# A change to a kernel

A Trainium2 kernel in Tile for eight cores. Each change is traced through the code before it is run; then its result is given, and at the end why.

## The inputs

From the reference program:

~~~python
kernel_name = 'mk_adj_resnorm_d4_adj_r2_6e0825'
~~~

The reference program's inputs, by name, type and shape, before any split over the cores:

~~~text
x: bfloat16 [8, 1024, 64]
adj: bfloat16 [1024, 1024]
L0_gnn_H: bfloat16 [1024, 64]
L0_gnn_W: bfloat16 [64, 64]
L0_gnn_W_ind: bfloat16 [64, 64]
L0_gnn_a_node: bfloat16 [64]
L0_gnn_a_gn: bfloat16 [64]
L0_gnn_a_ge: bfloat16 [64]
L0_gnn_fcW: bfloat16 [64, 128]
L0_gnn_fcb: bfloat16 [128]
L0_gnn_av: bfloat16 [128]
L1_gnn_Wh: bfloat16 [8, 64, 128]
L1_gnn_bh: bfloat16 [8, 128]
L1_gnn_W_out: bfloat16 [1024, 64]
L1_gnn_b_out: bfloat16 [64]
L2_gnn_intervention_value: bfloat16 [1, 64]
L2_gnn_W1: bfloat16 [64, 128]
L2_gnn_b1: bfloat16 [64]
L2_gnn_W2: bfloat16 [64, 64]
L2_gnn_b2: bfloat16 [64]
L3_gnn_W: bfloat16 [64, 64]
L3_gnn_a: bfloat16 [128]
~~~

## The kernel

This version passes the check below. Parts that the changes do not touch are left out, as marked.

~~~python
import numpy as np
import ml_dtypes
import concourse.bass as bass
import concourse.tile as tile
from concourse import mybir
F32 = mybir.dt.float32
BF = mybir.dt.bfloat16
ACT = mybir.ActivationFunctionType
ALU = mybir.AluOpType
AX = mybir.AxisListType
_N_CORES = 8
_GROUPS = [list(range(8))]
_SLOTS = 12
_NEG = -1.0e30
def input_shard_spec():
    return {"x": (("core_a", "core_b", "hbm"), None, None)}
def _windows():
    w = (1.0 + np.arange(1024)) ** -0.5
    w = w / w.mean()
    p = np.clip(0.00390625 * w[:, None] * w[None, :], 0.0, 1.0)
    np.fill_diagonal(p, 1.0)
    pg = np.stack([1.0 - np.prod(1.0 - p[g * 64:(g + 1) * 64], axis=0) for g in range(16)])
# ... lines 23 to 34 left out
    off = np.concatenate([[0], np.cumsum(nb)]) * 128
    return ([int(v) for v in nb], [int(v) for v in nbg], lo.tolist(), wid.tolist(),
            [int(v) for v in top], [int(v) for v in off[:-1]], int(off[-1]))
_NB, _NBG, _LO, _WID, _TOP, _OFF, _SLT = _windows()
_WMAX = max(128, max(max(w) for w in _WID[:4]))
_OKN = 651
_ALL = 127.5
def _constants():
    idx = np.arange(128)
    tri = np.tile(np.triu(np.ones((64, 64), np.float32)), (2, 1))
# ... lines 45 to 49 left out
    iota = np.tile(np.arange(256, dtype=np.float32), (128, 1))
# ... lines 51 to 55 left out
    for k, v in parts.items():
        offs[k] = (n, n + v.shape[1])
        cols.append(v)
        n += v.shape[1]
    return np.ascontiguousarray(np.concatenate(cols, 1)), offs
def kernel(tc, ins, outs):
    _emit(tc, ins, outs, None)
def _emit(tc, ins, outs, dbg):
    nc = tc.nc
    V, S, G, T = nc.vector, nc.scalar, nc.gpsimd, nc.tensor
    def mm(out, lhsT, rhs, start=True, stop=True):
        return T.matmul(out, lhsT, rhs, start=start, stop=stop, skip_group_check=True)
    from contextlib import ExitStack
    with ExitStack() as ctx:
        cp = ctx.enter_context(tc.sbuf_pool(name="consts", bufs=1))
        wp = ctx.enter_context(tc.sbuf_pool(name="work", bufs=1))
        rp = ctx.enter_context(tc.sbuf_pool(name="rot", bufs=2))
        pp = ctx.enter_context(tc.psum_pool(name="psum", bufs=1))
        def pa(name):
            return pp.tile([128, 1024], F32, name=name, tag="A", bufs=2)
        def pb(shape, name, dt=F32):
            return pp.tile(shape, dt, name=name, tag="B", bufs=3)
        def pc_(shape, name, dt=F32):
            return pp.tile(shape, dt, name=name, tag="C", bufs=1)
        home = {}
        def sb(shape, name, dt=BF, tag=None, pool=wp):
            tag = tag or name
            return home.setdefault(tag, pool).tile(shape, dt, name=name, tag=tag)
        def cb(shape, name, dt=BF, tag=None):
            return sb(shape, name, dt, tag, cp)
        S.preload_act_table_set("exp_and_others")
        cnp, coff = _constants()
        cst_d = nc.inline_tensor(cnp.astype(ml_dtypes.bfloat16), name="kconst")
        cst = cb([128, cnp.shape[1]], "cst")
        def cc(k, p0=0, p1=128):
            a, b = coff[k]
            return cst[p0:p1, a:b]
        def load(shape, name, src, eng=None, dt=BF):
            t_ = cb(shape, name, dt)
            (eng or nc.sync).dma_start(out=t_[:], in_=src)
            return t_
        col = lambda k: ins[k][:].rearrange("(p o) -> p o", o=1)
        row = lambda k: ins[k][:].rearrange("(o f) -> o f", o=1).to_broadcast([128, 64])
# ... lines 99 to 122 left out
        lod = nc.inline_tensor(np.tile(np.concatenate([np.array(_LO, np.float32).T.reshape(-1),
# ... lines 124 to 130 left out
        adjT = cb([128, 8, 1024], "adjT")
        QQ = cb([128, 8, 2, 8, 64], "QQ")
        for mt in range(8):
            nc.sync.dma_start_transpose(out=adjT[:, mt, :], in_=ins["adj"][:, mt * 128:(mt + 1) * 128])
        rep_d = nc.inline_tensor(np.tile(np.eye(64), (1, 8)).astype(ml_dtypes.bfloat16), name="krep")
        for hf in range(2):
            r = slice(64 - hf * 64, 128 - hf * 64)
            nc.sync.dma_start(out=QQ[r, :, hf, :, :].rearrange("p t h j -> p t (h j)"),
                              in_=rep_d[:, :][:, None, :].to_broadcast([64, 8, 512]))
        bo = load([128, 64], "bo", row("L1_gnn_b_out"), nc.gpsimd)
        iv = load([64, 1], "iv", ins["L2_gnn_intervention_value"][0, :].rearrange("(p o) -> p o", o=1), nc.gpsimd)
        W1 = load([64, 128], "W1", ins["L2_gnn_W1"][:, :], nc.gpsimd)
        W2 = cb([64, 2, 64], "W2")
        nc.gpsimd.dma_start(out=W2[:, 0, :], in_=ins["L2_gnn_W2"][:, :])
        b1 = cb([128, 1], "b1")
        nc.gpsimd.dma_start(out=b1[0:64, :], in_=col("L2_gnn_b1"))
        nc.gpsimd.dma_start(out=b1[64:128, :], in_=col("L2_gnn_b1"))
        b2 = load([64, 1], "b2", col("L2_gnn_b2"), nc.gpsimd)
        b2B = load([128, 64], "b2B", row("L2_gnn_b2"), nc.gpsimd)
        W3 = load([64, 64], "W3", ins["L3_gnn_W"][:, :], nc.gpsimd)
        a3 = load([64, 2], "a3", ins["L3_gnn_a"][:].rearrange("(o p) -> p o", p=64), nc.gpsimd)
        ones = cb([128, 128], "ones")
        G.memset(ones[:], 1.0)
        okt = cb([128, _OKN], "okt")
        okn = [0]
        def okay(src, op, val, eng=None):
            sh = list(src.shape)
            n = int(np.prod(sh[1:]))
            o = okt[0:sh[0], okn[0]:okn[0] + n]
            if len(sh) == 3:
                o = o.rearrange("p (a b) -> p a b", a=sh[1])
            elif len(sh) == 4:
                o = o.rearrange("p (a b c) -> p a b c", a=sh[1], b=sh[2])
            (eng or G).tensor_scalar(o, src, val, None, op)
            okn[0] += n
        navc = cb([128, 1], "navc")
        V.tensor_scalar(navc[:], fca[:, 1:2], -1.0, None, ALU.mult)
        fcbf = cb([128, 1], "fcbf", F32)
        V.tensor_copy(fcbf[:], fca[:, 0:1])
        pidx4 = cb([128, 1], "pidx4", F32)
        V.tensor_scalar(pidx4[:], cc("pidx"), 4.0, None, ALU.add)
        eps = cb([128, 1], "eps", F32)
        V.memset(eps[:], 1e-5)
        def layernorm(pre, outs_, parts=2, ordered=False):
            n = 8 // parts
            for i in range(parts):
                c = slice(i * n, i * n + n)
                st = rp.tile([128, n, 6], F32, name="ln_st", tag="ln_st")
                ag = rp.tile([128, n, 2], F32, name="ln_ag", tag="ln_ag")
                for t in range(n):
                    V.bn_stats(st[:, t, :], pre[:, i * n + t, :])
                for t in range(n):
                    V.bn_aggr(ag[:, t, :], st[:, t, :])
                lnv = rp.tile([128, n], F32, name="ln_ln", tag="ln_ln")
                with tc.issue_after(rstd_i.ins) if ordered and i else ExitStack():
                    S.activation(lnv[:], ag[:, :, 1], ACT.Ln, bias=eps[:])
                rstd = rp.tile([128, n], F32, name="ln_rstd", tag="ln_rstd")
                rstd_i = S.activation(rstd[:], lnv[:], ACT.Exp, scale=-0.5)
                cent = rp.tile([128, n, 64], F32, name="ln_cent", tag="ln_cent")
                V.tensor_tensor(cent[:], pre[:, c, :], ag[:, :, 0:1].to_broadcast([128, n, 64]), ALU.subtract)
                for eng, o in outs_:
                    eng.tensor_tensor(o[:, c, :], cent[:], rstd[:, :, None].to_broadcast([128, n, 64]), ALU.mult)
        ps = pb([64, 1024], "ps_xT", BF)
        for t in range(8):
            T.transpose(ps[:, t * 128:(t + 1) * 128], xn[:, t, :], I128)
        xT = cb([64, 1024], "xT")
        S.activation(xT[:], ps[:], ACT.Copy)
        maskN = cb([128, 8, 2, 64], "maskN")
        V.tensor_scalar(maskN[:, :, 0, :], Hn[:], 0.0, None, ALU.is_gt)
        V.tensor_copy(maskN[:, :, 1, :], maskN[:, :, 0, :])
        ps = pb([128, 512], "ps_mT", BF)
        for t in range(8):
            T.transpose(ps[(t // 4) * 64:(t // 4) * 64 + 64, (t % 4) * 128:(t % 4) * 128 + 128], maskN[:, t, 0, :], I128)
        maskP = cb([128, 512], "maskP")
        V.tensor_copy(maskP[:], ps[:])
        ps = pb([64, 64], "ps_wt", BF)
        T.transpose(ps[:], Wx[:, 0:64], I64)
        WT = cb([64, 64], "WT")
        V.tensor_copy(WT[:], ps[:])
        ps = pb([64, 2], "ps_wa")
        mm(ps[:], WT[:], avec[:])
        V.tensor_copy(Wx[:, 64:66], ps[:])
        bg = tc.high_priority(-4000)
        bg.__enter__()
        pct = pc_([128, 8, 16], "ps_cnt")
        for t in range(8):
            for mt in range(8):
                mm(pct[:, mt, t * 2:t * 2 + 2], adjN[:, t, mt * 128:(mt + 1) * 128], cc("half"))
        mem = sb([128, 8, 16], "mem")
        V.tensor_scalar(mem[:], pct[:], 1.0, None, ALU.min)
        prk_ = pc_([128, 8, 16], "ps_rank")
        for mt in range(8):
            mm(prk_[:, mt, :], cc("triu"), mem[:, mt, :], start=mt == 0, stop=False)
        for mt in range(7):
            mm(prk_[:, mt + 1:8, :], ones[:], mem[:, mt:mt + 1, :].to_broadcast([128, 7 - mt, 16]), start=False)
        key = sb([128, 8, 16], "rkey", F32)
        V.tensor_tensor(key[:], prk_[:], mem[:], ALU.mult)
        V.tensor_tensor(key[:], key[:], lot[:, 0:128].rearrange("p (a g) -> p a g", g=16), ALU.subtract)
        kl = sb([128, 8, 8, 2], "kl")
        V.tensor_copy(kl[:].rearrange("p t m g -> p m t g"), key[:].rearrange("p m (t g) -> p m t g", g=2))
        iotaW = cb([128, _WMAX, 16], "iotaW")
        G.tensor_copy(iotaW[:], cc("iota")[:, 1:_WMAX + 1][:, :, None].to_broadcast([128, _WMAX, 16]))
        LN = cb([128, 2, _SLT], "LN")
        negc = cb([128, 1], "negc", F32)
        V.memset(negc[:], _NEG)
        for t in range(8):
            for hf in range(2):
# ... lines 238 to 242 left out
        def selectors(t):
            W = max(_WID[t])
            if t < 4:
# ... lines 246 to 250 left out
                Sel[t] = [[sel[:, 0:_WID[t][mt], 2 * mt + hf] for hf in range(2)] for mt in range(8)]
                return
            sel = cb([128, sum(_WID[t]), 2], f"sel{t}")
            sl = []
            o = 0
            for mt in range(8):
                W = _WID[t][mt]
# ... lines 258 to 276 left out
        we = sb([128, 8], "we", F32)
        S.activation(we[:].rearrange("p (a t) -> p a t", a=2), sl0[:], ACT.Exp)
        hN = cb([128, 8, 65], "hN")
        S.activation(hN[:].rearrange("p (a t) f -> p a t f", a=2)[:, :, :, 0:64], phv[:, :, :, 0:64], ACT.Copy)
# ... lines 281 to 290 left out
        for hf in range(2):
            r = slice(hf * 64, hf * 64 + 64)
            mm(pcum[r, :], tri[r, :], maskP[r, :])
        rden = sb([128, 1], "rden", F32)
# ... lines 295 to 298 left out
        ex = sb([128, 64], "ex", F32)
        S.activation(ex[:], aggn[:, 1, :], ACT.Exp)
        yN = cb([128, 8, 65], "yN")
        S.activation(yN[:, :, 0:64], psy[:], ACT.Copy)
        G.memset(yN[:, :, 64:65], 1.0)
        keyP = cb([128, 512], "keyP")
        V.tensor_tensor(keyP[:], pcum[:], maskP[:], ALU.mult)
        V.tensor_scalar(ex[:], ex[:], 1.0, -1.0, ALU.min, ALU.add)
        heN = sb([128, 64], "heN")
        V.tensor_tensor(heN[:], ex[:], aggn[:, 1, :], ALU.max)
# ... lines 309 to 320 left out
        t1 = sb([128, 128], "t1")
        S.activation(t1[:], pst[:], ACT.Tanh, bias=fcbf[:])
        OHs = cb([128, 4, 512], "OHs")
        for k in range(3):
# ... lines 325 to 327 left out
        wb = gw[:, 1:2]
        S.activation(wb, pse[:], ACT.Exp)
        pcn = pa("ps_cumN")
        pcnv = pcn[:].rearrange("p (a c) -> p a c", a=2)[:, :, 0:256].rearrange("p a (t e) -> p a t e", t=4)
        for t in range(8):
            r = slice((t // 4) * 64, (t // 4) * 64 + 64)
            mm(pcnv[:, t // 4, t % 4, :], maskP[r, (t % 4) * 128:(t % 4) * 128 + 128], tri[r, :])
        keyN = cb([128, 8, 66], "keyN")
        V.tensor_tensor(keyN[:, :, 0:64].rearrange("p (a t) e -> p a t e", a=2), pcnv,
                        maskN[:, :, 0, :].rearrange("p (a t) e -> p a t e", a=2), ALU.mult)
        rem = sb([128, 8], "rem")
        V.tensor_scalar(rem[:].rearrange("p (a t) -> p a t", a=2), pcnv[:, :, :, 63], 3.0, 0.0, ALU.subtract, ALU.max)
        pbs = pb([128, 8], "ps_base")
        mm(pbs[:], cc("tris"), rem[:])
# ... lines 342 to 371 left out
        bg.__enter__()
        g1, g2 = tc.issue_after(dve_gate.ins), tc.issue_after(pe_gate.ins)
        g1.__enter__()
        g2.__enter__()
# ... lines 376 to 383 left out
        V.tensor_tensor(W0[:], WhT[:, :, None, :].to_broadcast([128, 8, 2, 64]),
                        WhT[:, :, 63:64, None].to_broadcast([128, 8, 2, 64]), ALU.subtract)
        Wb = sb([128, 8, 2, 64], "Wb", BF, "G2")
        V.tensor_copy(Wb[:], W0[:])
# ... lines 388 to 401 left out
        B2 = cb([128, 8, 64], "B2")
        S.activation(B2[:], ps[:], ACT.Copy, scale=0.01)
        def gather(out, t, lhs, bk, swap=False):
            started = set()
            for mt in range(8):
                W = _WID[t][mt]
                for hf in range(2):
                    lo = _LO[2 * t + hf][mt]
                    x0, x1_ = max(lo, bk * 512), min(lo + W, bk * 512 + 512)
                    if x0 < x1_:
                        o = (64 - hf * 64) if swap else hf * 64
                        mm(out[o:o + 64, x0 - bk * 512:x1_ - bk * 512], lhs(mt, hf),
                           Sel[t][mt][hf][:, x0 - lo:x1_ - lo], start=hf not in started, stop=False)
                        started.add(hf)
        def neg(t):
            for bk in range((_NB[t] + 3) // 4):
                pn = pc_([128, 512], "ps_N")
                gather(pn, t, lambda mt, hf: adjT[:, mt, t * 128 + hf * 64:t * 128 + hf * 64 + 64], bk, True)
                for hf in range(2):
                    r = slice(64 - hf * 64, 128 - hf * 64)
                    n = min(_TOP[2 * t + hf] - bk * 512, 512)
                    o = _OFF[t] + bk * 512
                    if n > 0:
                        S.activation(LN[r, hf, o:o + n], pn[r, 0:n], ACT.Identity, scale=-_NEG, bias=negc[r, :])
        for t in (0, 1, 4, 5):
            neg(t)
# ... lines 428 to 433 left out
        for hf in range(2):
            r = slice(hf * 64, hf * 64 + 64)
            mm(plv[:, hf, :, 0:3], I128, hN[:, hf * 4:hf * 4 + 4, 64:65].to_broadcast([128, 4, 3]), stop=False)
            for t in range(4):
                mm(plv[:, hf, t, 3:4], OHn[:, :, hf * 4 + t], hN[:, hf * 4 + t, 64:65], start=False, stop=False)
        for t in range(4):
            for k in range(4):
                for hf in range(2):
                    r = slice(hf * 64, hf * 64 + 64)
                    mm(pgw[:, hf, t, k, :], OHs[r, k, t * 128:(t + 1) * 128], gw[r, :], start=False)
        betaf = sb([128, 8, 4], "betaf", F32)
        beta = sb([128, 8, 4], "beta")
        S.activation(betaf[:].rearrange("p (a t) k -> p a t k", a=2), plv, ACT.Tanh, scale=0.5)
        V.tensor_scalar(beta[:], betaf[:], 0.5, 0.5, ALU.mult, ALU.add)
        U = cb([128, 8, 65, 4], "U")
# ... lines 449 to 452 left out
        for t2 in range(4):
            pD = pa("ps_D")
            pDv = pD[:].rearrange("p (a b k f) -> p a b k f", a=2, b=2, k=4)
            for a in range(2):
                t = t2 * 2 + a
                r = slice((t // 4) * 64, (t // 4) * 64 + 64)
                mm(pDv[:, a, 0, 0:3, :], I128, hN[:, t:t + 1, 0:64].to_broadcast([128, 3, 64]), stop=False)
                mm(pDv[:, a, 0, 3, :], OHn[:, :, t], hN[:, t, 0:64], start=False, stop=False)
                for k in range(4):
                    mm(pDv[:, a, :, k, :], OHs[r, k, (t % 4) * 128:(t % 4) * 128 + 128],
                       aggn[r, :, :].rearrange("p a f -> p (a f)"), start=False)
            tq = slice(t2 * 2, t2 * 2 + 2)
            DA = rp.tile([128, 2, 2, 64, 4], BF, name="DA", tag="P", bufs=3)
            after = tc.issue_after(E_i[t2 - 2].ins) if t2 >= 2 else ExitStack()
            with after:
                S.activation(DA[:].rearrange("p a b f k -> p (a b) k f"), pDv.rearrange("p a b k f -> p (a b) k f"),
                             ACT.Copy)
            z = rp.tile([128, 2, 64, 4], BF, name="z", tag="z")
            V.tensor_tensor(z[:], DA[:, :, 0], beta[:, tq, None, :].to_broadcast([128, 2, 64, 4]), ALU.mult)
            V.tensor_tensor(z[:], z[:], DA[:, :, 1], ALU.add)
            E = rp.tile([128, 2, 64, 4], BF, name="E", tag="E")
# ... lines 474 to 538 left out
            pre = sb([128, 8, 64], "pre", F32, "pre")
            pre_gate = V.tensor_tensor(pre[:], pm[:], q0[:], ALU.add)
            return pre, pre_gate, q0_i
        pre, pre_gate, q0_i = pair_attention(pair, True)
# ... lines 543 to 555 left out
        def turn(a):
            for t in range(a * 4, a * 4 + 4):
                for hf in range(2):
                    r = slice(hf * 64, hf * 64 + 64)
                    g = T.transpose(ps[r, t, :], xa[r, t, :], eye[r, hf * 64:hf * 64 + 64])
            V.tensor_copy(xaX[:, a * 4:a * 4 + 4, :], ps[:, a * 4:a * 4 + 4, :])
            return g
        def query(t):
            pq = pb([128, 8, 64], "ps_q")
            for h in range(8):
                for hf in range(2):
                    r = slice(hf * 64, hf * 64 + 64)
                    mm(pq[r, h, :], A2[r, h, :], xaX[r, t, :], start=h == 0, stop=False)
            prod = rp.tile([128, 8, 64], BF, name="prod", tag="prod")
            V.tensor_tensor(prod[:], pq[:], xaX[:, t:t + 1, :].to_broadcast([128, 8, 64]), ALU.mult)
            g = mm(pq[:].rearrange("p h j -> p (h j)"), cc("cneg"), prod[:].rearrange("p h j -> p (h j)"), start=False)
            S.activation(QQ[0:64, t, 0, :, :], pq[0:64, :, :], ACT.Copy)
            V.tensor_copy(QQ[64:128, t, 1, :, :], pq[64:128, :, :])
            return g
        Vs = cb([128, _SLT // 128, 2, 64], "Vs")
        def keys(t):
            keys_x(t)
            keys_v(t)
        def keys_x(t):
            for bk in range((_NB[t] + 3) // 4):
                px = pc_([128, 512], "ps_x")
                gather(px, t, lambda mt, hf: xa[:, mt, :], bk)
                for hf in range(2):
                    r = slice(hf * 64, hf * 64 + 64)
                    n = min(_TOP[2 * t + hf] - bk * 512, 512)
                    o = _OFF[t] + bk * 512
                    if n > 0:
                        V.tensor_copy(LN[r, hf, o:o + n], px[r, 0:n])
        def keys_v(t):
            lst = [(b, hf) for b in range(_NB[t]) for hf in range(2) if b < _NBG[2 * t + hf]]
            for c in range(0, len(lst), 8):
                part = lst[c:c + 8]
                pv = pb([128, 8, 64], "ps_V")
                for i, (b, hf) in enumerate(part):
                    mm(pv[:, i, :], LN[:, hf, _OFF[t] + b * 128:_OFF[t] + (b + 1) * 128], eye[:, hf * 64:hf * 64 + 64])
                o = (_OFF[t] // 128) * 2 + c
                g = V.tensor_copy(Vs[:].rearrange("p b a f -> p (b a) f")[:, o:o + len(part), :], pv[:, 0:len(part), :])
            return g
# ... lines 599 to 615 left out
        def scores(t, u):
            pS = pa("ps_S")
            for i, (hf, b) in enumerate(u):
                q = slice(_OFF[t] + b * 128, _OFF[t] + (b + 1) * 128)
                mm(pS[:, i * 512:(i + 1) * 512], LN[:, hf, q], QQ[:, t, hf, :, :].rearrange("p h j -> p (h j)"))
            P = rp.tile([128, 1024], BF, name="P", tag="P", bufs=3)
            n = len(u) * 512
            S.activation(P[:, 0:n], pS[:, 0:n], ACT.Exp)
            return P
        def values(t, u, last, P):
            first = t not in pU
            if first:
                pU[t] = pb([128, 4, 2, 64], "ps_U")
            for i, (hf, b) in enumerate(u):
                for hp in range(4):
                    mm(pU[t][:, hp, hf, :], P[:, i * 512 + hp * 128:i * 512 + hp * 128 + 128],
                       Vs[:, _OFF[t] // 128 + b, hf, :], start=first and i == 0 and hp == 0, stop=False)
        def hidden(t):
            pu = pU.pop(t)
            V.reciprocal(rhA[:, t], pu[:, :, :, 63])
            un = rp.tile([128, 4, 2, 64], BF, name="un", tag="z")
            V.tensor_tensor(un[:], pu[:], rhA[:, t, :, :, None].to_broadcast([128, 4, 2, 64]), ALU.mult)
            pt = pb([128, 512], "ps_uT", BF)
            for hp in range(4):
                T.transpose(pt[:, hp * 128:hp * 128 + 128], un[:, hp, :, :].rearrange("p a f -> p (a f)"), I128)
            ut = rp.tile([128, 8, 64], BF, name="ut", tag="E")
            V.tensor_copy(ut[:].rearrange("p h j -> p (h j)"), pt[:])
            return t, ut
        def hidden2(t, ut):
# ... lines 645 to 650 left out
            R = rp.tile([128, 8, 2, 64], BF, name="R", tag="R", bufs=2)
# ... lines 652 to 663 left out
        HK = cb([66, 1024], "HK", BF, "OHn")
        HQ = cb([66, 1024], "HQ", BF, "OHp")
        G.memset(V2[:, :, 64:65], 1.0)
        G.memset(HK[64:66, :], 1.0)
        def out_prologue(t0, t1):
# ... lines 669 to 674 left out
            hx = rp.tile([128, n, 66], BF, name="hx", tag="prod")
# ... lines 676 to 684 left out
        def out_scores(nh, m2):
            pS = pa("ps_S2")
            cols = slice(nh * 512, nh * 512 + 512)
            for i in range(2):
                mt = 2 * m2 + i
                mm(pS[:, i * 512:i * 512 + 512], HK[:, mt * 128:(mt + 1) * 128], HQ[:, cols], stop=False)
                mm(pS[:, i * 512:i * 512 + 512], I128, negT[:, mt, cols], start=False)
            P = rp.tile([128, 2, 512], BF, name="P", tag="P", bufs=3)
            S.activation(P[:].rearrange("p a b -> p (a b)"), pS[:], ACT.Exp)
            return nh, m2, P
        pO = {}
        def out_values(nh, m2, P):
            if nh not in pO:
                pO[nh] = pb([128, 4, 65], "ps_O")
            for i in range(2):
                mt = 2 * m2 + i
                for t in range(4):
                    mm(pO[nh][:, t, :], P[:, i, t * 128:(t + 1) * 128], V2[:, mt, :],
                       start=m2 == 0 and i == 0 and t == 0, stop=mt == 7)
        def keep_warm(n):
            pw = pc_([128, 512], "ps_warm")
            for _ in range(n):
                mm(pw[:], I128, adjT[:, 0, 0:512])
# ... lines 708 to 710 left out
        def out_finish(a):
            c = slice(a * 4, a * 4 + 4)
            V.reciprocal(ro[:, c], pO[a][:, :, 64])
            V.tensor_tensor(oo[:, c, :], pO[a][:, :, 0:64], ro[:, c, None].to_broadcast([128, 4, 64]), ALU.mult)
            V.scalar_tensor_tensor(oo[:, c, :], oo[:, c, :], 0.01, oo[:, c, :], ALU.mult, ALU.max)
            V.tensor_tensor(pre1[:, c, :], oo[:, c, :], x1[:, c, :], ALU.add)
# ... lines 717 to 720 left out
        def finish_hidden():
            hidden2(*hid)
            for at, a, b in ((4, 0, 4), (6, 4, 7), (7, 7, 8)):
                if hid[0] == at:
                    out_prologue(a, b)
        for i, (t, u, last) in enumerate(units):
            P = scores(t, u)
# ... lines 728 to 762 left out
        with tc.issue_after(xa_gate.ins), tc.issue_after(xx_gate.ins):
# ... lines 764 to 800 left out
            V.tensor_copy(wa3[:], ps[:, 0:128])
        with tc.high_priority(-200), tc.issue_after(xa_gate.ins):
            kw = sb([128, 8, 16], "kw", F32, "pd_")
            G.tensor_tensor(kw[:], key[:], lot[:, 128:256].rearrange("p (a g) -> p a g", g=16), ALU.subtract)
            okay(kw[:], ALU.is_le, 0.0)
            km = sb([128, 8, 16], "km", F32, "ps_")
            G.tensor_tensor(km[:], key[:], mem[:], ALU.mult)
            G.tensor_tensor(km[:], km[:], mem[:], ALU.subtract)
            okay(km[:], ALU.is_ge, 0.0)
            okay(we[:], ALU.is_lt, 1e25)
# ... lines 811 to 827 left out
        def fill(n):
            for _ in range(n):
                mm(pbin[:, 192:508], I128, adjT[:, 0, 0:316], start=False, stop=False)
        def binary(i0, i1):
            for i in range(i0, i1):
                dd = Db[i // 8][:, (i % 8) * 128:(i % 8 + 1) * 128]
                mm(pbin[:, 0:128], dd, dd, start=i == 0, stop=i == 63)
        binary(0, 24)
        for t in range(8):
            for h2 in range(4):
                for hf in range(2):
                    o = 128 + t * 8 + h2 * 2 + hf
                    mm(pbin[:, o:o + 1], QQ[:, t, hf, 2 * h2:2 * h2 + 2, :].rearrange("p h j -> p (h j)"),
                       eye[:, hf * 64 + 63:hf * 64 + 64], start=False, stop=False)
        pre = pre1
        x2 = cb([128, 8, 64], "x2", F32)
        xb2 = cb([128, 8, 64], "xb2")
        layernorm(pre[:], [(V, xb2[:]), (G, x2[:])])
        if dbg is not None and "x2" in dbg:
            nc.sync.dma_start(out=dbg["x2"][:, :].rearrange("(t p) f -> p t f", p=128), in_=x2[:])
        x2c_i, v_i = [None], [None]
        def layer2(x2, xb2):
# ... lines 850 to 854 left out
            for step in range(3):
                ph = [pb([128, 256], "ps_h2") for _ in range(2)]
                u = rp.tile([128, 2, 2, 2, 64], BF, name="u", tag="z")
                def gathered(tiles, c, first=False, last=False):
                    for i, mt in enumerate(tiles):
                        for hf in range(2):
                            st = first if isinstance(first, bool) else first[hf]
                            mm(ph[c][hf * 64:hf * 64 + 64, :], u[:, (mt % 4) // 2, mt // 4, mt % 2, :],
                               adjT[:, mt, hf * 512 + c * 256:hf * 512 + c * 256 + 256],
                               start=st and i == 0, stop=last and i == len(tiles) - 1)
                def rectified(c):
                    hT[c] = rp.tile([128, 256], BF, name="hT", tag="E")
                    S.activation(hT[c][:], ph[c][:], ACT.Relu, bias=(b1f if step == 0 else b1e)[:])
                if step == 0:
                    pua = pa("ps_u")
                    pu = [pua[:, k * 512:k * 512 + 256].rearrange("p (t f) -> p t f", t=4) for k in range(2)]
                    for a in range(2):
                        cols = slice(a * 512, a * 512 + 512)
                        own = slice(a * 64, a * 64 + 64)
                        for t in range(a * 4, a * 4 + 4):
                            for k in range(1 + a):
                                T.transpose(ps[k * 64:k * 64 + 64, t * 128:(t + 1) * 128], xb2[:, t, :], I128)
                        fill((3, 3)[a])
                        rows = slice(0, 64 + 64 * a)
                        V.tensor_copy(vT[rows, cols], ps[rows, cols])
                        if a == 0:
# ... lines 881 to 889 left out
                        for c in range(2):
                            gathered(range(a * 4, a * 4 + 4), c, (False, a == 0), a == 1)
                            if a == 1:
                                rectified(c)
                else:
                    hs = list(hT)
                    for q in range(2):
                        pua = pa("ps_u")
                        for t in range(2):
                            for k in range(2):
                                r = slice(k * 64, k * 64 + 64)
                                mm(pua[:, k * 512 + t * 64:k * 512 + t * 64 + 64], hs[q][r, t * 128:t * 128 + 128],
                                   L2M[r, 1, :])
                        V.tensor_tensor(u[:, q], pua[:].rearrange("p (k c) -> p k c", k=2)[:, :, 0:128].rearrange(
                            "p k (t f) -> p k t f", t=2), uc[:, None, None, :].to_broadcast([128, 2, 2, 64]), ALU.add)
                        for k in range(2):
                            r = slice(k * 64, k * 64 + 64)
                            mm(ph[q][r, :], L2M[r, 0, :], hs[q][r, :], start=q == 0, stop=False)
                        for c in range(2):
                            gathered([q * 2, q * 2 + 4, q * 2 + 1, q * 2 + 5], c, q == 0 and c == 1, q == 1)
                            if q == 1:
                                rectified(c)
            pvs = [pb([128, 4, 64], "ps_v") for _ in range(2)]
            for q in range(2):
                for t in range(2):
                    for k in range(2):
                        r = slice(k * 64, k * 64 + 64)
                        v_i[0] = mm(pvs[k][:, q * 2 + t, :], hT[q][r, t * 128:t * 128 + 128], L2T[r, 2, :])
            pre = sb([128, 8, 64], "pre2", F32, "pre")
            for a in range(2):
                V.tensor_tensor(pre[:, a * 4:a * 4 + 4, :], pvs[a][:], x2c[:, a * 4:a * 4 + 4, :], ALU.add)
            return pre
        pre = layer2(x2, xb2)
        adjP = negT
        with tc.high_priority(-200), tc.issue_after(x2c_i[0].ins):
            for mt in (1, 3, 0, 2, 4, 5, 6, 7):
                G.tensor_copy(adjP[:, mt, :].rearrange("m (t p) -> m t p", t=8),
                              adjT[:, mt, :].rearrange("m (p t) -> m t p", t=8))
        with tc.issue_after(v_i[0].ins):
            binary(24, 64)
        bin_ = sb([128, 128], "bin_", F32, "pd_")
        with tc.high_priority(-100):
            V.tensor_tensor(bin_[:], pbin[:, 0:128], I128, ALU.mult)
            okay(bin_[:], ALU.is_le, 0.0)
        xb3 = cb([128, 8, 64], "xb3", BF, "maskP")
        layernorm(pre[:], [(V, xb3[:])])
        if dbg is not None and "x3" in dbg:
            d3 = sb([128, 8, 64], "d3", F32, "fc")
            V.tensor_copy(d3[:], xb3[:])
# ... lines 939 to 947 left out
        for a in range(2):
            c = slice(a * 512, a * 512 + 512)
            for t in range(a * 4, a * 4 + 4):
                T.transpose(ps[:, t * 128:(t + 1) * 128], xb3[:, t, :], I128)
# ... lines 952 to 956 left out
            if a == 0:
                S.activation(R3v[:, 0:64, :], pe1v[:, 0:64, :], ACT.Exp, scale=0.8)
            fill((0, 0)[a])
        E2 = sb([128, 8], "E2", F32)
        S.activation(E2[:].rearrange("p (a t) -> p a t", a=2), pwv[:, :, :, 64], ACT.Exp)
        S.activation(R3v[:, 64:128, :], pe1v[:, 64:128, :], ACT.Exp, scale=0.8)
        F2 = sb([128, 8], "F2", F32)
        S.activation(F2[:].rearrange("p (a t) -> p a t", a=2), pwv[:, :, :, 64], ACT.Exp, scale=0.2)
        nF2 = sb([128, 8], "nF2", F32)
        V.tensor_scalar(nF2[:], F2[:], -1.0, None, ALU.mult)
        e12 = sb([128, 2, 4, 2], "e12", F32)
        S.activation(e12[:], pwv[:, :, :, 64:66], ACT.Square)
        okay(e12[:], ALU.is_lt, 900.0)
        with tc.high_priority(-400):
            okay(rhA[:].rearrange("p t a b -> p t (a b)"), ALU.is_lt, 1e31)
            okay(rhA[:].rearrange("p t a b -> p t (a b)"), ALU.is_gt, 1e-30)
# ... lines 973 to 981 left out
        FW = sb([128, 8, 65], "FW", BF, "keyN")
# ... lines 983 to 987 left out
        x3r = sb([128, 8, 64], "x3r", F32, "fd")
        with tc.high_priority(-60):
            S.activation(x3r[:], px[:], ACT.Copy)
        pO = [pb([128, 4, 65], "ps_O3") for _ in range(2)]
# ... lines 992 to 994 left out
        for mt in (1, 3, 5, 7):
            Ps[mt] = sb([128, 1024], f"P3_{mt}", BF, {1: "pairT", 3: "R2", 5: "G1", 7: "G2"}[mt])
            S.activation(Ps[mt][:], R3[:], ACT.Relu, scale=E2[:, mt:mt + 1], bias=nF2[:, mt:mt + 1])
            if split[mt] is G:
                G.tensor_tensor(Ps[mt][:], Ps[mt][:], adjP[:, mt, :], ALU.mult)
        opened = []
        def linear(tiles):
            for m in tiles:
                for t in range(8):
                    mm(pO[t // 4][:, t % 4, :], adjP[:, m, t * 128:(t + 1) * 128], FW[:, m, :],
                       start=not opened and t % 4 == 0, stop=False)
                opened.append(m)
        linear([1, 3])
        for i, mt in enumerate(order):
            if mt not in split:
                Ps[mt] = rp.tile([128, 1024], BF, name="P3", tag="R" if mt == 6 else "P", bufs=2 if mt == 6 else 3)
                V.tensor_scalar(Ps[mt][:], R3[:], E2[:, mt:mt + 1], F2[:, mt:mt + 1], ALU.mult, ALU.max)
            if split.get(mt) is not G:
                V.tensor_tensor(Ps[mt][:], Ps[mt][:], adjP[:, mt, :], ALU.mult)
            P3v = Ps[mt][:].rearrange("m (t p) -> m t p", t=8)
            for t in range(8):
                mm(pO[t // 4][:, t % 4, :], P3v[:, t, :], Wh3[:, mt, :], start=False, stop=i == 7)
            linear(([5], [7], [], [], [], [], [], [])[i])
        assert okn[0] == _OKN, okn
        spare = sb([128, 1], "spare")
        S.activation(spare[:], pbin[:, 192:193], ACT.Copy)
        oks = sb([128, 1], "oks", F32)
        S.activation(okt[:], okt[:], ACT.Copy, accum_out=oks[:])
        okl = sb([128, 9], "okl")
        G.tensor_scalar(okl[:, 8:9], oks[:], _OKN - 0.5, None, ALU.is_gt)
        r3 = sb([128, 8], "r3", F32)
        o3 = sb([128, 8, 64], "o3", F32, "fa")
        for a in range(2):
            V.reciprocal(r3[:, a * 4:a * 4 + 4], pO[a][:, :, 64])
        V.tensor_scalar(okl[:, 0:8], r3[:], 1e20, None, ALU.is_lt)
        if dbg is not None and "ok" in dbg:
            nc.sync.dma_start(out=dbg["ok"][:, :], in_=okt[:])
        okm = sb([128, 1], "okm")
        V.tensor_reduce(okm[:], okl[:], axis=AX.X, op=ALU.min)
        pok = pbin[:, 511:512]
        mm(pok, ones[:], okm[:])
        bad = sb([128, 1], "bad", mybir.dt.int32)
        V.tensor_scalar(bad[:], pok, _ALL, None, ALU.is_lt)
        pre3 = sb([128, 8, 64], "pre3", F32, "Vs")
        e3 = sb([128, 8, 64], "e3", F32, "fb")
        q3 = sb([128, 8, 64], "q3", F32, "fc")
        for a in range(2):
            c = slice(a * 4, a * 4 + 4)
            V.tensor_tensor(o3[:, c, :], pO[a][:, :, 0:64], r3[:, c, None].to_broadcast([128, 4, 64]), ALU.mult)
            S.activation(e3[:, c, :], o3[:, c, :], ACT.Exp)
            V.scalar_tensor_tensor(q3[:, c, :], o3[:, c, :], 0.0, x3r[:, c, :], ALU.max, ALU.add)
            V.scalar_tensor_tensor(pre3[:, c, :], e3[:, c, :], 1.0, q3[:, c, :], ALU.min, ALU.add)
        def slow():
            def gat_rows(KT, hN_, D, nt, An):
                pS = pa("ps_gs")
                for c in range(2):
                    mm(pS[:, c * 512:c * 512 + 512], KT[:, nt * 128:nt * 128 + 128], KT[:, c * 512:c * 512 + 512])
                sc = sb([128, 1024], "gs_s", F32, "sel0")
                V.tensor_tensor(sc[:], pS[:], An[:, nt, :], ALU.mult)
                zz = sb([128, 1024], "gs_z", BF, "sel2")
                V.tensor_scalar(zz[:], sc[:], 0.0, -1e16, ALU.is_equal, ALU.mult)
                V.tensor_tensor(sc[:], sc[:], zz[:], ALU.add)
                return attend(sc, [hN_[:, mt, 0:D] for mt in range(8)], D)
            def attend(sc, vals, D):
                mx = sb([128, 1], "gs_m", F32)
                V.reduce_max(mx[:], sc[:], axis=AX.X)
                V.tensor_scalar(mx[:], mx[:], -1.0, None, ALU.mult)
                den = sb([128, 1], "gs_d", F32)
                Pf = rp.tile([128, 1024], BF, name="Pf", tag="P", bufs=3)
                S.activation(Pf[:], sc[:], ACT.Exp, bias=mx[:], accum_out=den[:])
                pt = pb([128, 1024], "ps_gT", BF)
                for mt in range(8):
                    T.transpose(pt[:, mt * 128:mt * 128 + 128], Pf[:, mt * 128:mt * 128 + 128], I128)
                PT = rp.tile([128, 1024], BF, name="PT", tag="P", bufs=3)
                V.tensor_copy(PT[:], pt[:])
                pn = pb([128, 128], "ps_gn")
                for mt in range(8):
                    mm(pn[:, 0:D], PT[:, mt * 128:mt * 128 + 128], vals[mt], start=mt == 0, stop=mt == 7)
                rd = sb([128, 1], "gs_r", F32)
                V.reciprocal(rd[:], den[:])
                return pn, rd
            def turned(tiles, name, tag, n=64):
                pt = pb([n, 1024], "ps_tu", BF)
                for t in range(8):
                    T.transpose(pt[:, t * 128:t * 128 + 128], tiles[t], I128)
                o = cb([n, 1024], name, BF, tag)
                V.tensor_copy(o[:], pt[:])
                return o
            def elu(dst, src, tmp):
                V.tensor_scalar(tmp, src, 0.0, None, ALU.min)
                S.activation(tmp, tmp, ACT.Exp)
                V.tensor_scalar(dst, src, 0.0, None, ALU.max)
                V.scalar_tensor_tensor(dst, tmp, -1.0, dst, ALU.add, ALU.add)
            def masked(dst, sc, mk, neg_, tmp):
                V.tensor_scalar(tmp, mk, 1.0, neg_, ALU.subtract, ALU.mult)
                V.tensor_tensor(dst, sc, mk, ALU.mult)
                V.tensor_tensor(dst, dst, tmp, ALU.add)
            def rows_of(view):
                An = cb([128, 8, 1024], "An", BF, "adjN")
                for t in range(8):
                    pt = pb([128, 1024], "ps_An", BF)
                    for mt in range(8):
                        T.transpose(pt[:, mt * 128:mt * 128 + 128], view(t, mt), I128)
                    V.tensor_copy(An[:, t, :], pt[:])
                return An
            An = rows_of(lambda t, mt: adjT[:, mt, t * 128:t * 128 + 128])
            xTs = turned([xn[:, t, :] for t in range(8)], "xTs", "xT")
# ... lines 1102 to 1117 left out
            den = sb([128, 1], "gs_d", F32)
            S.activation(tm[:], sl[:], ACT.Exp, bias=mx[0:64], accum_out=den[0:64])
            rd = sb([128, 1], "gs_r", F32)
            V.reciprocal(rd[0:64], den[0:64])
# ... lines 1122 to 1126 left out
            alT = rp.tile([128, 8, 64], BF, name="s_alT", tag="z")
# ... lines 1128 to 1139 left out
            for t in range(8):
                mm(pg_[:], alT[:, t, :], hs[:, t, 0:64], start=t == 0, stop=t == 7)
            ag = sb([64, 64], "s_ag")
            V.tensor_copy(ag[:], pg_[:])
            agf = sb([64, 64], "s_agf", F32, "gej")
            V.tensor_copy(agf[:], pg_[:])
# ... lines 1146 to 1149 left out
            V.tensor_copy(heb[:, 0, :], hef[:])
            V.tensor_copy(heb[:, 1, :], ag[:])
            pt = pb([64, 3, 128], "ps_sT", BF)
            T.transpose(pt[:, 0, 0:64], heb[:, 0, :], I64)
# ... lines 1154 to 1160 left out
            ts = sb([128, 64], "s_ts", BF, "heT")
            S.activation(ts[:], pp_[:, 0, :], ACT.Tanh, bias=fcbf[:])
            avB = sb([128, 128], "s_avB", BF, "t1")
            V.tensor_copy(avB[:], fca[:, 1:2].to_broadcast([128, 128]))
# ... lines 1165 to 1169 left out
            for e0 in range(0, 64, 16):
                pS = pa("ps_sB")
                for e in range(16):
                    ec = sb([64, 128], "s_ec", BF, "heb")
                    V.tensor_copy(ec[:], eye[0:64, e0 + e:e0 + e + 1].to_broadcast([64, 128]))
                    mm(pS[:, e * 64:e * 64 + 64], ec[:], ag[:])
                V.tensor_copy(agB[:, e0:e0 + 16, :].rearrange("p e f -> p (e f)"), pS[:])
            gs = sb([128, 8, 64], "s_g", F32, "fa")
            for t in range(8):
# ... lines 1179 to 1184 left out
                den = sb([128, 1], "gs_d", F32)
                S.activation(lc[:], lc[:], ACT.Exp, bias=mx[:], accum_out=den[:])
                rd = sb([128, 1], "gs_r", F32)
                V.reciprocal(rd[:], den[:])
                V.tensor_scalar(lc[:], lc[:], rd[:], None, ALU.mult)
                S.activation(lt[:], sg[:, 1, :], ACT.Tanh, scale=0.5, bias=hg[:, t:t + 1])
                V.tensor_scalar(lt[:], lt[:], 0.5, 0.5, ALU.mult, ALU.add)
                for c in range(4):
                    es = slice(c * 16, c * 16 + 16)
                    dm = sb([128, 2, 16, 64], "s_d", F32, "LN")
                    d, m = dm[:, 0], dm[:, 1]
                    V.tensor_tensor(d, hs[:, t:t + 1, 0:64].to_broadcast([128, 16, 64]), agB[:, es, :], ALU.subtract)
                    V.tensor_tensor(d, d, lt[:, es, None].to_broadcast([128, 16, 64]), ALU.mult)
                    V.tensor_tensor(d, d, agB[:, es, :], ALU.add)
# ... lines 1199 to 1202 left out
                    if c == 0:
                        V.tensor_copy(gs[:, t, :], gp[:])
                    else:
                        V.tensor_tensor(gs[:, t, :], gs[:, t, :], gp[:], ALU.add)
            ys = cb([128, 8, 65], "s_y", BF, "U")
# ... lines 1208 to 1212 left out
            prs = rp.tile([128, 8, 2, 64], BF, name="s_pair", tag="E")
# ... lines 1214 to 1224 left out
            xas = cb([128, 8, 64], "s_xa", BF, "xa")
            layernorm(pre_s[:], [(V, xas[:]), (G, x1s[:])])
            xT1 = turned([xas[:, t, :] for t in range(8)], "s_xT1", "xT")
            hacc = sb([128, 8, 64], "s_hacc", F32, "fa")
            V.memset(hacc[:], 0.0)
            with tc.For_i(0, 8, 1) as h:
                whs = sb([64, 128], "s_wh", BF, "t1")
                V.tensor_copy(whs[:], Wh[:, bass.ds(h, 1), :].rearrange("p o d -> p (o d)"))
# ... lines 1233 to 1265 left out
            hTo = turned([hbs[:, t, :] for t in range(8)], "s_hTo", "xT")
            pre_s = sb([128, 8, 64], "s_pre1", F32, "pre")
            for nt in range(8):
                pn, rd = gat_rows(hTo, hbs, 64, nt, An)
# ... lines 1270 to 1274 left out
            xb2s = cb([128, 8, 64], "s_xb2", BF, "xb2")
            layernorm(pre_s[:], [(V, xb2s[:]), (G, x2s[:])])
            pre_s = layer2(x2s, xb2s)
            xb3s = cb([128, 8, 64], "s_xb3", BF, "maskP")
            layernorm(pre_s[:], [(V, xb3s[:])])
            xT3 = turned([xb3s[:, t, :] for t in range(8)], "s_xT3", "xT")
            An3 = rows_of(lambda t, mt: adjT[:, mt, :].rearrange("m (p t) -> m t p", t=8)[:, t, :])
            wa2 = sb([64, 128], "s_wa2", BF, "t1")
            V.tensor_copy(wa2[:], W3T[:, 64:65].to_broadcast([64, 128]))
            w3s = rp.tile([128, 8, 64], BF, name="s_w3", tag="z")
            pw_ = pb([128, 8, 64], "ps_s4")
            for t in range(8):
                mm(pw_[:, t, :], xT3[:, t * 128:t * 128 + 128], W3T[:, 0:64])
            V.tensor_copy(w3s[:], pw_[:])
            x3v_ = xT3[:].rearrange("f (p t) -> f t p", t=8)
            pe_ = pb([128, 8], "ps_s5")
            px_ = pb([128, 8, 64], "ps_s6", BF)
            for t in range(8):
                mm(pe_[:, t:t + 1], x3v_[:, t, :], W3T[:, 65:66])
                T.transpose(px_[:, t, :], x3v_[:, t, :], I64)
            e1s = sb([128, 8], "s_e1", F32)
            V.tensor_copy(e1s[:], pe_[:])
            x3s = sb([128, 8, 64], "s_x3", F32, "fd")
            V.tensor_copy(x3s[:], px_[:])
            oS = sb([128, 8, 64], "s_o3", F32, "fa")
            for t in range(8):
                pS = pa("ps_s7")
                for c in range(2):
                    mm(pS[:, c * 512:c * 512 + 512], wa2[:], xT3[:, c * 512:c * 512 + 512])
                sc = sb([128, 1024], "s_sc3", F32, "sel0")
                V.tensor_scalar(sc[:], pS[:], e1s[:, t:t + 1], None, ALU.add)
                V.scalar_tensor_tensor(sc[:], sc[:], 0.2, sc[:], ALU.mult, ALU.max)
                m3 = sb([128, 1024], "s_m3", BF, "sel2")
                V.tensor_scalar(m3[:], An3[:, t, :], 0.0, None, ALU.is_gt)
                tm3 = sb([128, 1024], "s_tm3", F32, "LN")
                masked(sc[:], sc[:], m3[:], 9e15, tm3[:])
                pn, rd = attend(sc, [w3s[:, mt, :] for mt in range(8)], 64)
                V.tensor_scalar(oS[:, t, :], pn[:, 0:64], rd[:], None, ALU.mult)
            es_ = sb([128, 8, 64], "s_es", F32, "fb")
            elu(oS[:], oS[:], es_[:])
            V.tensor_tensor(pre3[:], oS[:], x3s[:], ALU.add)
        redo = nc.values_load(bad[0:1, 0:1], min_val=0, max_val=1)
        xo = cb([128, 512], "xo")
        with tc.If(redo > 0, preferred_fallthrough_block=False) as arm:
            slow()
            layernorm(pre3[:], [(V, xo[:].rearrange("p (t f) -> p t f", t=8))], ordered=True)
        with arm.Else():
            layernorm(pre3[:], [(V, xo[:].rearrange("p (t f) -> p t f", t=8))], ordered=True)
        if dbg is not None:
            nc.sync.dma_start(out=dbg["o"][:, :].rearrange("(p t) f -> p (t f)", p=128), in_=xo[:])
            return
        ov = outs[0][:, :, :].rearrange("r (p t) f -> p r (t f)", p=128)
        ev = [QQ[:, 2 * i:2 * i + 2].rearrange("p t a h j -> p (t a h j)").rearrange("p (r f) -> p r f", r=8)
              for i in range(2)]
        with tc.collective(replica_groups=_GROUPS, shared_outs=ev, sems=2) as cl:
            for i in range(2):
                cl.remote_dma_broadcast_einops(ev[i], xo[:, i * 256:i * 256 + 256], remote_sem=cl.sems[i],
                                               repeat="R p f -> S p R f")
            for i in range(2):
                cl.wait_inc(cl.sems[i], 16, acquire=[ev[i]])
        for i in range(2):
            nc.sync.dma_start(out=ov[:, :, i * 256:i * 256 + 256], in_=ev[i])
~~~

## The check

Each version is built for the chip and then run in the instruction-level simulator with its race detector on. The run must end, and the outputs must be finite and agree with the reference within bounds. A version can fail by a data race, a semaphore race, a deadlock, NaN or inf, wrong values, a read of memory that it has not written, or a refusal by the build. The simulator fills memory that was never written with NaN and refuses most reads of bytes that still belong to an earlier tile. Tile gives a tile its slot at its first write; tiles of one tag take their slots in the order in which the code first writes them, while other ready work may be reordered; a deadlock over slots is found when the kernel is built.

## Change 1, to the kernel above

~~~diff
--- before.py
+++ after.py
@@ -173,23 +173,29 @@
         V.memset(eps[:], 1e-5)
         def layernorm(pre, outs_, parts=2, ordered=False):
             n = 8 // parts
+            last = None
             for i in range(parts):
-                c = slice(i * n, i * n + n)
-                st = rp.tile([128, n, 6], F32, name="ln_st", tag="ln_st")
-                ag = rp.tile([128, n, 2], F32, name="ln_ag", tag="ln_ag")
-                for t in range(n):
-                    V.bn_stats(st[:, t, :], pre[:, i * n + t, :])
-                for t in range(n):
-                    V.bn_aggr(ag[:, t, :], st[:, t, :])
-                lnv = rp.tile([128, n], F32, name="ln_ln", tag="ln_ln")
-                with tc.issue_after(rstd_i.ins) if ordered and i else ExitStack():
-                    S.activation(lnv[:], ag[:, :, 1], ACT.Ln, bias=eps[:])
-                rstd = rp.tile([128, n], F32, name="ln_rstd", tag="ln_rstd")
-                rstd_i = S.activation(rstd[:], lnv[:], ACT.Exp, scale=-0.5)
-                cent = rp.tile([128, n, 64], F32, name="ln_cent", tag="ln_cent")
-                V.tensor_tensor(cent[:], pre[:, c, :], ag[:, :, 0:1].to_broadcast([128, n, 64]), ALU.subtract)
-                for eng, o in outs_:
-                    eng.tensor_tensor(o[:, c, :], cent[:], rstd[:, :, None].to_broadcast([128, n, 64]), ALU.mult)
+                cent, rstd, last = centred(pre, i * n, n, last if ordered else None)
+                scaled(cent, rstd, i * n, n, outs_)
+        def centred(pre, t0, n, after=None):
+            c = slice(t0, t0 + n)
+            st = rp.tile([128, n, 6], F32, name="ln_st", tag="ln_st")
+            ag = rp.tile([128, n, 2], F32, name="ln_ag", tag="ln_ag")
+            for t in range(n):
+                V.bn_stats(st[:, t, :], pre[:, t0 + t, :])
+            for t in range(n):
+                V.bn_aggr(ag[:, t, :], st[:, t, :])
+            lnv = rp.tile([128, n], F32, name="ln_ln", tag="ln_ln")
+            with tc.issue_after(after.ins) if after is not None else ExitStack():
+                S.activation(lnv[:], ag[:, :, 1], ACT.Ln, bias=eps[:])
+            rstd = rp.tile([128, n], F32, name="ln_rstd", tag="ln_rstd")
+            last = S.activation(rstd[:], lnv[:], ACT.Exp, scale=-0.5)
+            cent = rp.tile([128, n, 64], F32, name="ln_cent", tag="ln_cent")
+            V.tensor_tensor(cent[:], pre[:, c, :], ag[:, :, 0:1].to_broadcast([128, n, 64]), ALU.subtract)
+            return cent, rstd, last
+        def scaled(cent, rstd, t0, n, outs_):
+            for eng, o in outs_:
+                eng.tensor_tensor(o[:, t0:t0 + n, :], cent[:], rstd[:, :, None].to_broadcast([128, n, 64]), ALU.mult)
         ps = pb([64, 1024], "ps_xT", BF)
         for t in range(8):
             T.transpose(ps[:, t * 128:(t + 1) * 128], xn[:, t, :], I128)
@@ -1044,6 +1050,8 @@
             S.activation(e3[:, c, :], o3[:, c, :], ACT.Exp)
             V.scalar_tensor_tensor(q3[:, c, :], o3[:, c, :], 0.0, x3r[:, c, :], ALU.max, ALU.add)
             V.scalar_tensor_tensor(pre3[:, c, :], e3[:, c, :], 1.0, q3[:, c, :], ALU.min, ALU.add)
+            if a == 0:
+                ready = centred(pre3[:], 0, 4)
         def slow():
             def gat_rows(KT, hN_, D, nt, An):
                 pS = pa("ps_gs")
@@ -1319,7 +1327,10 @@
             slow()
             layernorm(pre3[:], [(V, xo[:].rearrange("p (t f) -> p t f", t=8))], ordered=True)
         with arm.Else():
-            layernorm(pre3[:], [(V, xo[:].rearrange("p (t f) -> p t f", t=8))], ordered=True)
+            xv = [(V, xo[:].rearrange("p (t f) -> p t f", t=8))]
+            scaled(ready[0], ready[1], 0, 4, xv)
+            rest = centred(pre3[:], 4, 4)
+            scaled(rest[0], rest[1], 4, 4, xv)
         if dbg is not None:
             nc.sync.dma_start(out=dbg["o"][:, :].rearrange("(p t) f -> p (t f)", p=128), in_=xo[:])
             return
~~~

### Trace

1. The hunks, in diff order.
   - Hunk 1 splits `layernorm` into `centred` (statistics, Ln, Exp, subtract) and `scaled` (multiply). It touches tags `ln_st`, `ln_ag`, `ln_ln`, `ln_rstd`, `ln_cent` in pool `rp` (bufs=2). The `issue_after` argument becomes `after`.
   - Hunk 2 adds `ready = centred(pre3[:], 0, 4)` inside the last fast-path loop at `a == 0`, ahead of `slow()` and of `tc.If`.
   - Hunk 3 changes the `Else` arm: it scales `ready`, then runs `centred(pre3[:], 4, 4)` and `scaled`. The `If` arm keeps `slow()` and the full `layernorm(..., ordered=True)`.

2. Refactored `layernorm`, parts=2, n=4. Trip i=0: `centred(pre, 0, 4, None)`, `c = slice(0, 4)`, `bn_stats` reads `pre[:, 0..3, :]`. Trip i=1: t0=4, `c = slice(4, 8)`, reads 4..7. The old code had `i * n + t` and `slice(i * n, i * n + n)`, which give the same numbers. `scaled` writes `o[:, 0:4, :]` and `o[:, 4:8, :]`, as before. All shapes agree: `cent` is [128,4,64] and `rstd[:, :, None]` broadcasts to it.

3. The ordering argument. With `ordered=True`, i=0 passes `None` and i=1 passes the first Exp, so the second Ln follows the first Exp on ScalarE, as in the old `if ordered and i`. With `ordered=False`, `None` goes in on both trips and `ExitStack()` is used. `last` is bound before the loop. `centred` and `scaled` are defined directly after `layernorm`, before any printed call. The names resolve.

4. Is `pre3` written before the early `centred` reads it? At a=0, `c = slice(0, 4)` and `V.scalar_tensor_tensor(pre3[:, c, :], e3[:, c, :], 1.0, q3[:, c, :], ALU.min, ALU.add)` fills tiles 0..3. `centred(pre3[:], 0, 4)` then reads exactly `pre3[:, 0:4, :]`. Tiles 4..7 come at a=1 and on the fast path are read only by `rest`, in the `Else`. No unwritten element is read. The a=1 write covers a disjoint range, and any edge drawn between it and the earlier read points forward in code order.

5. Engines at the new place. VectorE gains four `bn_stats`, four `bn_aggr` and one subtract on SBUF fp32; ScalarE gains a Ln and an Exp. Their neighbours are `S.activation(e3[:, c, :], ..., ACT.Exp)` for a=0 and a=1. Can ScalarE and VectorE wait on each other in a ring? Ln waits on `ag` from VectorE; a=1's Exp waits on `o3` from VectorE; neither VectorE input depends on the new Ln or Exp. The chain only goes forward. The Trainium skill's ScalarE page says that the back end puts a table load before each activation that needs one, so mixing Ln among Exps leaves values alone.

6. Lifetime across the branch. `ready[0]` is a `ln_cent` tile and `ready[1]` a `ln_rstd` tile, first written before the `If` and last read in the `Else` by `scaled(ready[0], ready[1], 0, 4, xv)`. Their releases depend on those readers, which come after the whole `If` arm in code order. During `slow()`, then, one of two slots of each of these two tags stays occupied. `ready`'s `ln_st`, `ln_ag` and `ln_ln` tiles have no reader past `centred`, so those slots are freed before the branch.

7. Can `slow()` deadlock with a single slot left? It calls `layernorm(pre_s[:], [(V, xas[:]), (G, x1s[:])])` first. Trip i=0: `ln_rstd` and `ln_cent` take the free slots, call them B; slots A hold `ready`. Readers of i=0's tiles are the V and G multiplies of the same trip. Trip i=1: `ln_rstd` needs a slot. Slots are taken from a pool of free ones, so it waits for B to come back after i=0's multiplies and does not need A. Those multiplies depend on `cent` and `rstd` of trip 0 only, not on anything of trip 1.
   The middle trips (calls for `xb2s`, `xb3s`) repeat this with B alone. The last, `layernorm(pre3[:], ...)` with ordering: trip 1's Ln follows trip 0's Exp, trip 1's Exp waits for B, which waits for trip 0's V multiply, which waits for trip 0's Exp. There is no cycle. If slots were instead handed out by strict rotation, trip 1 would require A, whose last reader lies in the `Else`, and the build would find a deadlock. The stated allocation is by free slots, so this is only residual doubt.

8. The `Else` slots. `scaled(ready...)` reads A. `rest` takes free slots: B was released by the last layernorm of the `If` arm. `rest` is written and read in the same arm. At most two live tiles per tag: `ready` and `rest`, within bufs=2. This closes without a stall that depends on later code.

9. Do the bytes of A survive to the `Else`? When `redo` is 0, `slow()` is not executed at all. When `redo` is 1, `Else` is not executed. And A is not reassigned while `ready` still has a reader pending, so no later tile owns it at the read. The check on another tile's bytes is not met.

10. The redo path's values. `slow()` overwrites `pre3` through `V.tensor_tensor(pre3[:], oS[:], x3s[:], ALU.add)`, a write after `ready`'s read. Its own `layernorm` recomputes both halves from the new `pre3`; the stale `ready` is not used in that arm. The redo result is unaffected.

11. The fast path's output. `xo` view `p (t f) -> p t f` with t=8: `scaled` fills `[:, 0:4, :]` from `ready` and `[:, 4:8, :]` from `rest`. All 512 columns are written before the `remote_dma_broadcast_einops` of `xo[:, 0:256]` and `xo[:, 256:512]`. `centred` yields the same `cent` and `rstd` as the old trips. The dropped `ordered` in this arm concerned a Ln placed after an Exp to limit table switching; one Ln and one Exp remain here, tied by `lnv`.

12. Instructions outside and inside the branch. The block is scheduled as a unit; it reads `ready`'s tiles, so writes to those come before it with generated semaphores. No explicit semaphore changed; the `cl.sems` waits stay as they were. No new tag or shape appears, so space is unchanged.

13. Weighing. Every new read has its writer earlier, index ranges are identical, and no wait was removed by hand. The riskiest new access is the `Else` read of `ready[0]` and `ready[1]` across `slow()`; it is closed by the slot being held until that reader, with slot B sufficing for all layernorms in between. The forecast is a pass, the main alternative being a build-time deadlock over `ln_rstd` or `ln_cent`.

Verdict before the run: it passes the check (chance of passing: 75 in 100).

### Result

The version passed the check.

## Why change 1 passed

A near version deadlocked:

~~~text
concourse.bass_interp.DeadlockException: Deadlock detected!
Tile q0_4209 (needed by I-4210, InstTensorScalarPtr from kernel.py::542) is waiting for a slot of tag 'fb' of pool 'work' (bufs=1); all of that tag's slots are held by e3_3095.
Tile s_hacc_4264 (needed by I-4265, InstMemset from kernel.py::1237) is waiting for a slot of tag 'fa' of pool 'work' (bufs=1); all of that tag's slots are held by pm_4211.
If the tiles on a line above must be live at the same time, raise bufs= for their tag or give some of them another tag.
[cut]
~~~

From that version to this one:

~~~diff
--- before.py
+++ after.py
@@ -1050,6 +1050,6 @@
             S.activation(e3[:, c, :], o3[:, c, :], ACT.Exp)
             V.scalar_tensor_tensor(q3[:, c, :], o3[:, c, :], 0.0, x3r[:, c, :], ALU.max, ALU.add)
+            V.scalar_tensor_tensor(pre3[:, c, :], e3[:, c, :], 1.0, q3[:, c, :], ALU.min, ALU.add)
             if a == 0:
-                V.scalar_tensor_tensor(pre3[:, c, :], e3[:, c, :], 1.0, q3[:, c, :], ALU.min, ALU.add)
                 ready = centred(pre3[:], 0, 4)
         def slow():
@@ -1330,5 +1330,4 @@
             xv = [(V, xo[:].rearrange("p (t f) -> p t f", t=8))]
             scaled(ready[0], ready[1], 0, 4, xv)
-            V.scalar_tensor_tensor(pre3[:, 4:8, :], e3[:, 4:8, :], 1.0, q3[:, 4:8, :], ALU.min, ALU.add)
             rest = centred(pre3[:], 4, 4)
             scaled(rest[0], rest[1], 4, 4, xv)
~~~

The easiest place to break is the lifetime of `e3` and `q3`, single-buffer tiles of tags `fb` and `fc` in pool `work`. The redo arm reuses at least `fb`: the message names tile `q0` waiting for `fb`, held by `e3`, and printed code puts `es_` under `fb` too.

In this version `V.scalar_tensor_tensor(pre3[:, c, :], e3[:, c, :], 1.0, q3[:, c, :], ALU.min, ALU.add)` stands in the loop for both values of `a`, so the last readers of `e3` and `q3` come before `tc.If`. Neither slot is held past the branch, so `fb` comes free for `slow()`.

The near version ran that line only at `a == 0` and read `e3[:, 4:8, :]` in the `Else`. The release of `e3` then lay behind the whole `If` arm, while `q0` inside that arm needed `fb`. The message's second line follows likely from the first: `s_hacc` waits for `fa`, held by `pm`, whose reader forms `pre` from `pm` and `q0`.

What the change newly keeps live across the branch is only `ready`'s `ln_cent` and `ln_rstd`; `pre3` was already read in the `Else` before it. They sit in `rp` with `bufs=2`, and `slow()`'s layernorms get by on the other slot of each tag, as the pass shows.

On a chip. No chip run of this version is shown, and a pass in the simulator leaves that open.

The trace in hindsight. The forecast was right. Steps 6 to 8 decided it: they found which tiles outlive the branch and that one slot of `ln_cent` and `ln_rstd` suffices inside `slow()`. Step 4 shows all of `pre3` written in the loop, but no step says that this is what ends `e3` and `q3`, the single-buffer case where the near version broke; the reasons are therefore partial.

Step 11 is right that one Ln and one Exp remain in that arm; the last layernorm of the fast path still runs two pairs, one of them now before the branch. The purpose it gives for `ordered`, "to limit table switching", is unsupported: no printed line states it.

The result settles step 7's doubt: no slot deadlock arises. Steps 7 and 10 speak of `slow()`, parts of which are left out.

To carry over. When work is moved across a Tile `If`, list every tile first written before the `If` whose last reader now lies in the `Else`, and compare its tag and `bufs` with what the `If` arm allocates; a `bufs=1` tag that such a tile holds and the arm reuses deadlocks at the build.
